# A change to a kernel

A Trainium2 kernel in Tile for eight cores. Each change is traced through the code before it is run; then its result is given, and at the end why.

## The inputs

From the reference program:

~~~python
kernel_name = 'mk_cond_resid_d4_seqx_r2_9fddeb'
~~~

The reference program's inputs, by name, type and shape, before any split over the cores:

~~~text
x: bfloat16 [4, 1024, 512]
cond_1024: bfloat16 [4, 512]
L1_cond_Wx: bfloat16 [512, 2048]
L1_cond_Wh: bfloat16 [512, 2048]
L1_cond_b: bfloat16 [2048]
L2_cond_W_f: bfloat16 [512, 512]
L2_cond_b_f: bfloat16 [512]
L2_cond_W_i: bfloat16 [512, 512]
L2_cond_b_i: bfloat16 [512]
L2_cond_W_h: bfloat16 [512, 512]
L2_cond_b_h: bfloat16 [512]
L3_cond_Wx: bfloat16 [512, 2048]
L3_cond_Wh: bfloat16 [512, 2048]
L3_cond_b: bfloat16 [2048]
~~~

## The kernel

This version passes the check below. Lines that stand in the diff are not repeated here, as marked.

~~~python
from concourse import mybir
import concourse.bass as bass
from concourse.masks import make_identity
from concourse.replica_groups import get_cc_xor_peer_info
ACT = mybir.ActivationFunctionType
OP = mybir.AluOpType
AX = mybir.AxisListType
BF = mybir.dt.bfloat16
# ... lines 9 to 15 stand in the diff
def input_shard_spec():
    return {}
def prefix_tree(eng, v, keep=lambda i: i):
    s = 1
    while s < 1024:
        a, c = v[:, 2 * s - 1::2 * s], v[:, s - 1::2 * s]
        keep(eng.tensor_tensor(out=a, in0=a, in1=c, op=OP.add))
        s *= 2
    s = 256
    while s >= 1:
        a, c = v[:, 3 * s - 1::2 * s], v[:, 2 * s - 1:1024 - s:2 * s]
        keep(eng.tensor_tensor(out=a, in0=a, in1=c, op=OP.add))
        s //= 2
def sequential(tc, ins, out):
    nc = tc.nc
    x, cond = ins["x"], ins["cond_1024"]
    with tc.sbuf_pool(name="seq", bufs=1) as sb, tc.psum_pool(name="seq_ps", bufs=2) as ps:
        ident = sb.tile([128, 128], BF, name="s_ident")
        make_identity(nc, ident[:])
        iota = sb.tile([128, 1024], F32, name="s_iota")
        nc.gpsimd.iota(iota[:], pattern=[[1, 1024]], base=0, channel_multiplier=0, allow_small_or_imprecise_dtypes=True)
        ones = sb.tile([128, 1024], F32, name="s_ones")
        nc.vector.memset(ones[:], 1.0)
        rows = sb.tile([128, 128], BF, name="s_rows")
        nc.vector.memset(rows[:], 0.0)
        nc.sync.dma_start(out=rows[0:16, :], in_=cond.rearrange("b (k p) -> (b k) p", p=128))
        nc.sync.dma_start(out=rows[16:32, :], in_=ins["L1_cond_b"].rearrange("(k p) -> k p", p=128))
        nc.sync.dma_start(out=rows[32:48, :], in_=ins["L3_cond_b"].rearrange("(k p) -> k p", p=128))
        for g, nm in enumerate(("L2_cond_b_f", "L2_cond_b_i", "L2_cond_b_h")):
            nc.sync.dma_start(out=rows[48 + 4 * g:52 + 4 * g, :], in_=ins[nm].rearrange("(k p) -> k p", p=128))
        vec = sb.tile([128, 64], F32, name="s_vec")
        pv = ps.tile([128, 1024], BF, name="s_pt")
        nc.tensor.transpose(pv[:, 0:128], rows[:], ident[:])
# ... lines 49 to 57 stand in the diff
                    nc.tensor.transpose(pt[:, t * 128:(t + 1) * 128], xs[:, t, k * 128:(k + 1) * 128], ident[:])
                ax = sb.tile([128, 1024], F32, name="s_f0")
                pi = sb.tile([128, 1024], F32, name="s_f1")
                cum = sb.tile([128, 1024], F32, name="s_f2")
                st = sb.tile([128, 4], F32, name="s_st")
                nc.scalar.activation(ax[:], pt[:], ACT.Abs, accum_out=st[:, 0:1])
                nc.vector.reciprocal(st[:, 0:1], st[:, 0:1])
                nc.vector.tensor_scalar(out=st[:, 0:1], in0=st[:, 0:1], scalar1=2.0, scalar2=None, op0=OP.mult)
                nc.scalar.activation(pi[:], ax[:], ACT.Exp, scale=st[:, 0:1], accum_out=st[:, 1:2])
# ... lines 67 to 76 stand in the diff
            nc.sync.dma_start(out=Wx[:], in_=ins[layer + "_cond_Wx"][:, :].rearrange("(k p) n -> p k n", p=128))
            nc.sync.dma_start(out=Wh[:], in_=ins[layer + "_cond_Wh"][:, :].rearrange("(k p) n -> p k n", p=128))
            h = sb.tile([128, 4, 4], BF, name="s_h")
            c = sb.tile([128, 4, 4], F32, name="s_c")
            nc.vector.tensor_copy(h[:], h0)
            nc.vector.memset(c[:], 0.0)
            with tc.For_i(0, 1024) as t:
                xt = sb.tile([128, 4, 4], BF, name="s_xt")
                nc.vector.tensor_copy(xt[:].unsqueeze(3), X[:, :, :, bass.ds(t, 1)])
                p = ps.tile([128, 16, 4], F32, name="s_pg")
                for M in range(16):
                    for k in range(4):
                        nc.tensor.matmul(p[:, M], Wx[:, k, M * 128:(M + 1) * 128], xt[:, k], start=(k == 0), stop=False)
                    for k in range(4):
                        nc.tensor.matmul(p[:, M], Wh[:, k, M * 128:(M + 1) * 128], h[:, k], start=False, stop=(k == 3))
                a = sb.tile([128, 16, 4], F32, name="s_a")
                nc.vector.tensor_tensor(out=a[:], in0=p[:], in1=bias.unsqueeze(2).to_broadcast([128, 16, 4]), op=OP.add)
                nc.scalar.activation(a[:, 0:12], a[:, 0:12], ACT.Sigmoid)
                nc.scalar.activation(a[:, 12:16], a[:, 12:16], ACT.Tanh)
                u = sb.tile([128, 4, 4], F32, name="s_u")
                nc.vector.tensor_tensor(out=u[:], in0=a[:, 0:4], in1=a[:, 12:16], op=OP.mult)
                nc.vector.tensor_tensor(out=c[:], in0=a[:, 4:8], in1=c[:], op=OP.mult)
                nc.vector.tensor_tensor(out=c[:], in0=c[:], in1=u[:], op=OP.add)
                nc.scalar.activation(u[:], c[:], ACT.Tanh)
                nc.vector.tensor_tensor(out=h[:], in0=a[:, 8:12], in1=u[:], op=OP.mult)
                nc.vector.tensor_tensor(out=X[:, :, :, bass.ds(t, 1)], in0=xt[:].unsqueeze(3), in1=h[:].unsqueeze(3), op=OP.add)
        lstm("L1", vec[:, 16:32])
        w2 = sb.tile([128, 4, 3, 512], BF, name="s_w2")
        for g, nm in enumerate(("L2_cond_W_f", "L2_cond_W_i", "L2_cond_W_h")):
            w2r = sb.tile([128, 4, 512], BF, name="s_w2r")
            nc.sync.dma_start(out=w2r[:], in_=ins[nm][:, :].rearrange("(m p) d -> p m d", p=128))
            for k in range(4):
                pt = ps.tile([128, 1024], BF, name="s_pt")
                for m in range(4):
                    nc.tensor.transpose(pt[:, m * 128:(m + 1) * 128], w2r[:, m, k * 128:(k + 1) * 128], ident[:])
                nc.vector.tensor_copy(w2[:, k, g], pt[:, 0:512])
# ... lines 113 to 119 stand in the diff
                n = sb.tile([128, 1024], F32, name="s_f2")
                s = sb.tile([128, 1024], F32, name="s_f3")
                for c in range(2):
                    sl = slice(c * 512, (c + 1) * 512)
# ... lines 124 to 130 stand in the diff
                nc.vector.tensor_tensor(out=f[:], in0=f[:], in1=s[:], op=OP.mult)
                nc.vector.tensor_tensor(out=i_[:], in0=i_[:], in1=s[:], op=OP.mult)
                nc.vector.tensor_tensor(out=n[:], in0=n[:], in1=i_[:], op=OP.mult)
                nc.vector.tensor_scalar(out=f[:], in0=f[:], scalar1=eps[:], scalar2=None, op0=OP.add)
                nc.vector.tensor_tensor_scan(out=s[:, ::-1], data0=f[:, ::-1], data1=ones[:], initial=1.0, op0=OP.mult, op1=OP.mult)
# ... lines 136 to 153 stand in the diff
    out = outs[0]
    pid = nc.partition_id()
    half = nc.snap(pid % 2)
    b = nc.snap(pid // 2)
    partner = nc.snap(b * 2 + (1 - half))
    groups = [list(range(8))]
    with tc.sbuf_pool(name="sb", bufs=1) as sb, tc.psum_pool(name="ps", bufs=8) as ps:
        def psum(shape, dt=F32):
            t = ps.tile([128, 1024 // (1 if dt == BF else 2)], dt, name="pst", tag="g")
            n = 1
            for s in shape[1:]:
                n *= s
            ap = t[:, 0:n]
            if len(shape) == 3:
                ap = ap.rearrange("p (a b) -> p a b", a=shape[1])
            return ap
        xd = sb.tile([128, 8, 256], BF, name="xd")
        xt = sb.tile([128, 4, 512], BF, name="xt")
        rows = sb.tile([128, 128], BF, name="rows")
        nc.sync.dma_start(
            out=xd[:],
            in_=x[bass.ds(b, 1), :, bass.ds(half * 256, 256)].rearrange("o (c p) d -> p (o c) d", p=128),
        )
        nc.sync.dma_start(
            out=xt[:],
            in_=x[bass.ds(b, 1), bass.ds(half * 512, 512), :].rearrange("o (c p) d -> p (o c) d", p=128),
        )
        nc.vector.memset(rows[:], 0.0)
        nc.sync.dma_start(out=rows[0:4, :], in_=cond[bass.ds(b, 1), :].rearrange("o (k p) -> (o k) p", p=128))
        nc.sync.dma_start(out=rows[4:6, :], in_=cond[bass.ds(b, 1), bass.ds(half * 256, 256)].rearrange("o (k p) -> (o k) p", p=128))
        nc.sync.dma_start(out=rows[6:22, :], in_=ins["L1_cond_b"].rearrange("(k p) -> k p", p=128))
        rows2 = sb.tile([128, 128], BF, name="rows2")
        nc.vector.memset(rows2[:], 0.0)
        W = {}
        for nm in ("L1_cond_Wx", "L1_cond_Wh"):
            W[nm] = sb.tile([128, 4, 2048], BF, name=nm, tag=nm[3:])
            nc.sync.dma_start(out=W[nm][:], in_=ins[nm][:, :].rearrange("(k p) n -> p k n", p=128))
            if nm == "L1_cond_Wx":
                nc.sync.dma_start(out=rows2[0:16, :], in_=ins["L3_cond_b"].rearrange("(k p) -> k p", p=128))
                for g, nm2 in enumerate(("L2_cond_b_f", "L2_cond_b_i", "L2_cond_b_h")):
                    nc.sync.dma_start(out=rows2[16 + 4 * g:20 + 4 * g, :], in_=ins[nm2].rearrange("(k p) -> k p", p=128))
                w2raw = sb.tile([128, 3, 4, 512], BF, name="w2raw", tag="w2raw")
                for g, nm2 in enumerate(("L2_cond_W_f", "L2_cond_W_i", "L2_cond_W_h")):
                    nc.sync.dma_start(out=w2raw[:, g], in_=ins[nm2][:, :].rearrange("(m p) d -> p m d", p=128))
        ident = sb.tile([128, 128], BF, name="ident")
        make_identity(nc, ident[:])
        iota = sb.tile([128, 1028], F32, name="iota", tag="h0")[:, 0:1024]
        nc.gpsimd.iota(iota, pattern=[[1, 1024]], base=0, channel_multiplier=0, allow_small_or_imprecise_dtypes=True)
        ones = sb.tile([128, 1024], F32, name="ones")
        nc.vector.memset(ones[:], 1.0)
        eps = sb.tile([128, 1], F32, name="eps")
        nc.vector.memset(eps[:], 1e-8)
        first8 = sb.tile([128, 8], F32, name="first8")
        nc.vector.memset(first8[:], 0.0)
# ... lines 208 to 214 stand in the diff
        c01 = sb.tile([128, 2], F32, name="c01")
        nc.vector.memset(c01[:, 0:1], 0.0)
        nc.vector.memset(c01[:, 1:2], 1.0)
        odd = sb.tile([128, 1], F32, name="odd")
        nc.vector.tensor_copy(odd[:], c01[:, bass.ds(half, 1)])
        even = sb.tile([128, 1], F32, name="even")
        nc.vector.tensor_scalar(out=even[:], in0=odd[:], scalar1=-1.0, scalar2=1.0, op0=OP.mult, op1=OP.add)
        NX = 2 * SWEEPS
        thr_in = sb.tile([128, 2], F32, name="thr_in")
        thr_all = sb.tile([128, 8, 2], F32, name="thr_all")
        l2_in = sb.tile([128, 8], F32, name="l2_in")
# ... lines 226 to 238 stand in the diff
            s1 = sb.tile([128, 2], F32, name="s1")
            sc = sb.tile([128, 2], F32, name="sc")
            Ssum = sb.tile([128, 2], F32, name="Ssum")
            idx = sb.tile([128, 2], F32, name="idx")
            keep = tc.keep_in_program_order
            def choose(j):
                v = pi[:, j]
                keep(nc.vector.tensor_scalar(out=cum[:, j], in0=v, scalar1=Ssum[:, j:j + 1], scalar2=0.001, op0=OP.mult, op1=OP.add))
                keep(nc.vector.tensor_scalar(out=v, in0=cum[:, j], scalar1=rv[:, j:j + 1], scalar2=0.0, op0=OP.is_le, op1=OP.add, accum_out=idx[:, j:j + 1]))
                keep(nc.vector.scalar_tensor_tensor(out=v, in0=iota, scalar=idx[:, j:j + 1], in1=ax[:, j], op0=OP.is_equal, op1=OP.mult, accum_out=thr_in[:, j:j + 1]))
            for j in (1, 0):
                pt = psum([128, 1024], BF)
                for t in range(8):
                    nc.tensor.transpose(pt[:, t * 128:(t + 1) * 128], xd[:, t, j * 128:(j + 1) * 128], ident[:])
                nc.scalar.activation(ax[:, j], pt, ACT.Abs, accum_out=s1[:, j:j + 1])
                nc.vector.reciprocal(sc[:, j:j + 1], s1[:, j:j + 1])
                nc.vector.tensor_scalar(out=sc[:, j:j + 1], in0=sc[:, j:j + 1], scalar1=2.0, scalar2=None, op0=OP.mult)
            pv = psum([128, 128], BF)
            nc.tensor.transpose(pv, rows[:], ident[:])
            vec = sb.tile([128, 32], F32, name="vec")
            nc.vector.tensor_copy(vec[:], pv[:, 0:32])
            h0 = vec[:, 0:4]
            rv = vec[:, 4:6]
            bias1 = vec[:, 6:22]
            base8 = sb.tile([128, 8], F32, name="base8")
            nc.vector.memset(base8[:], 0.0)
            nc.vector.tensor_scalar(out=base8[:, 0:4], in0=h0, scalar1=even[:], scalar2=None, op0=OP.mult)
            nc.scalar.activation(pi[:, 1], ax[:, 1], ACT.Exp, scale=sc[:, 1:2], accum_out=Ssum[:, 1:2])
            prefix_tree(nc.gpsimd, pi[:, 1], keep)
# ... lines 268 to 275 stand in the diff
            for k in range(4):
                pt = psum([128, 512], BF)
                for t in range(4):
                    nc.tensor.transpose(pt[:, t * 128:(t + 1) * 128], xt[:, t, k * 128:(k + 1) * 128], ident[:])
                nc.scalar.activation(xa[:, k], pt, ACT.Abs)
                nc.scalar.activation(xT[:, k], pt, ACT.Copy)
            pv = psum([128, 128], BF)
            nc.tensor.transpose(pv, rows2[:], ident[:])
            vec2 = sb.tile([128, 32], F32, name="vec2")
            nc.scalar.activation(vec2[:], pv[:, 0:32], ACT.Copy)
            bias3 = vec2[:, 0:16]
            bf_, bi_, bh_ = vec2[:, 16:20], vec2[:, 20:24], vec2[:, 24:28]
            w2 = sb.tile([128, 4, 3, 512], BF, name="w2")
            for g in range(3):
                for k in range(4):
                    pt = psum([128, 512], BF)
                    for m in range(4):
                        nc.tensor.transpose(pt[:, m * 128:(m + 1) * 128], w2raw[:, g, m, k * 128:(k + 1) * 128], ident[:])
                    nc.scalar.activation(w2[:, k, g], pt, ACT.Copy)
            cc.wait_inc(sems[NX], inc, acquire=[thr_all[:]])
# ... lines 296 to 303 stand in the diff
            xw = sb.tile([128, 16, 512], BF, name="xw")
# ... lines 305 to 326 stand in the diff
                        squares.pop(0)()
                    while changed:
# ... lines 329 to 390 stand in the diff
                            keep(nc.vector.scalar_tensor_tensor(
# ... lines 392 to 432 stand in the diff
                nc.vector.tensor_tensor(out=d[:, 8:9], in0=d[:, 8:9], in1=d[:, 11:12], op=OP.mult)
                nc.vector.tensor_tensor(out=okay[:], in0=d[:, 8:9], in1=d[:, 9:10], op=OP.mult)
            def load3(nm):
                W[nm] = sb.tile([128, 4, 2048], BF, name=nm, tag=nm[3:])
                nc.sync.dma_start(out=W[nm][:], in_=ins[nm][:, :].rearrange("(k p) n -> p k n", p=128))
            lstm(W["L1_cond_Wx"], W["L1_cond_Wh"], bias1, 0, chk[0])
            load3("L3_cond_Wx")
# ... lines 440 to 445 stand in the diff
                for k in range(4):
                    nc.tensor.matmul(p, w2[:, k, g, m * 128:(m + 1) * 128], X[:, k], start=(k == 0), stop=(k == 3))
                return p
            def l2tile(nm, tag):
                return sb.tile([128, 512], F32, name=nm, tag=tag, bufs=2)
            gs = sb.tile([128, 4, 512], F32, name="gs", tag="xTa")
            suf4 = sb.tile([128, 4, 512], F32, name="suf4", tag="w2raw")
            infos = {}
            for m in range(4):
                fgs[m], igs[m] = l2tile("fg", f"gate{m % 2}"), l2tile("ig", f"gate{2 + m % 2}")
                nc.scalar.activation(fgs[m][:], proj(0, m), ACT.Sigmoid, bias=bf_[:, m:m + 1])
                nc.scalar.activation(igs[m][:], proj(1, m), ACT.Sigmoid, bias=bi_[:, m:m + 1])
                if m == 0:
                    keep(nc.vector.scalar_tensor_tensor(out=gs[:, m], in0=fgs[m][:], scalar=eps[:], in1=igs[m][:], op0=OP.add, op1=OP.add))
                    keep(nc.vector.reciprocal(gs[:, m], gs[:, m]))
                else:
                    keep(nc.gpsimd.tensor_tensor(out=gs[:, m], in0=fgs[m][:], in1=igs[m][:], op=OP.add))
            def ratio(m):
                keep(nc.vector.tensor_tensor(out=fgs[m][:], in0=fgs[m][:], in1=gs[:, m], op=OP.mult))
                if m == 0:
                    keep(nc.vector.tensor_scalar(out=fgs[m][:], in0=fgs[m][:], scalar1=eps[:], scalar2=None, op0=OP.add))
                else:
                    nc.scalar.activation(fgs[m][:], fgs[m][:], ACT.Identity, bias=eps[:])
            def info(m):
                infos[m] = l2tile("info", "tch" if m % 2 else "u")
                keep(nc.vector.scalar_tensor_tensor(out=infos[m][:], in0=proj(2, m), scalar=bh_[:, m:m + 1], in1=igs[m][:], op0=OP.add, op1=OP.mult))
            def products(m, between=None):
                suf = suf4[:, m]
                keep(nc.vector.tensor_tensor_scan(out=suf[:, ::-1], data0=fgs[m][:, ::-1], data1=ones[:, 0:512], initial=1.0, op0=OP.mult, op1=OP.mult))
                keep(nc.vector.tensor_tensor_scan(out=Pc[:, m], data0=fgs[m][:], data1=ones[:, 0:512], initial=1.0, op0=OP.mult, op1=OP.mult))
                if between is not None:
                    between(m)
# ... lines 478 to 484 stand in the diff
            for m in range(1, 4):
                keep(nc.scalar.activation(gs[:, m], gs[:, m], ACT.Exp, scale=-1.0))
            ratio(0)
            products(0, info)
            for m in range(1, 4):
                info(m)
            for m in range(1, 4):
                ratio(m)
                sums(m - 1)
                products(m)
            inc = bcast(l2_all[:], l2_in[:], sems[NX + 1])
            sums(3)
            cc.wait_inc(sems[NX + 1], inc, acquire=[l2_all[:]])
            pq = sb.tile([128, 8], F32, name="pq")
            nc.vector.tensor_copy(pq[:].unsqueeze(1), l2_all[:, bass.ds(partner, 1), :])
            al = sb.tile([128, 4], F32, name="al")
            be = sb.tile([128, 4], F32, name="be")
            ga = sb.tile([128, 4], F32, name="ga")
            nc.vector.tensor_scalar(out=al[:], in0=pq[:, 0:4], scalar1=even[:], scalar2=odd[:], op0=OP.mult, op1=OP.add)
            nc.vector.scalar_tensor_tensor(out=be[:], in0=pq[:, 4:8], scalar=odd[:], in1=l2_in[:, 0:4], op0=OP.mult, op1=OP.mult)
            nc.vector.tensor_scalar(out=ga[:], in0=pq[:, 0:4], scalar1=odd[:], scalar2=even[:], op0=OP.mult, op1=OP.add)
            nc.vector.tensor_tensor(out=ga[:], in0=ga[:], in1=h0, op=OP.mult)
            for sl in (slice(384, 512), slice(0, 384)):
                for m in range(4):
                    nc.scalar.activation(Pc[:, m, sl], Pc[:, m, sl], ACT.Identity, scale=ga[:, m:m + 1], bias=be[:, m:m + 1])
# ... lines 510 to 541 stand in the diff
    with tc.If(redo > 0):
        sequential(tc, ins, out)
~~~

## The check

Each version is built for the chip and then run in the instruction-level simulator with its race detector on. The run must end, and the outputs must be finite and agree with the reference within bounds. A version can fail by a data race, a semaphore race, a deadlock, NaN or inf, wrong values, a read of memory that it has not written, or a refusal by the build. The simulator fills memory that was never written with NaN and refuses most reads of bytes that still belong to an earlier tile. Tile gives a tile its slot at its first write; tiles of one tag take their slots in the order in which the code first writes them, while other ready work may be reordered; a deadlock over slots is found when the kernel is built.

## Change 1, to the kernel above

~~~diff
--- before.py
+++ after.py
@@ -9,7 +9,9 @@
 F32 = mybir.dt.float32
 SWEEPS = 4
 T = 128
-NB = 4
+BLOCKS = ((0, 128), (128, 128), (256, 128), (384, 128))
+LAST_BLOCKS = ((0, 64), (64, 64), (128, 128), (256, 128), (384, 128))
+NL = len(LAST_BLOCKS)
 POOL, SP = mybir.EngineType.Pool, mybir.EngineType.SP
 CHIP_ARMS = 128
 GATES = (0, 3, 1, 2)
@@ -49,9 +51,13 @@
         nc.vector.tensor_copy(vec[:], pv[:, 0:64])
         h0 = vec[:, 0:16].rearrange("p (b k) -> p k b", k=4)
         X = sb.tile([128, 4, 4, 1024], BF, name="s_X")
-        for b in range(4):
+        def batch(k, b):
+            return X[:, k, bass.ds(b, 1), :].rearrange("p o t -> p (o t)")
+        with tc.For_i(0, 4) as b:
             xs = sb.tile([128, 8, 512], BF, name="s_xs")
-            nc.sync.dma_start(out=xs[:], in_=x[b].rearrange("(c p) d -> p c d", p=128))
+            nc.sync.dma_start(out=xs[:], in_=x[bass.ds(b, 1)].rearrange("o (c p) d -> p (o c) d", p=128))
+            rv = sb.tile([128, 4], F32, name="s_rv")
+            nc.vector.tensor_copy(rv[:], vec[:, bass.ds(b * 4, 4)])
             for k in range(4):
                 pt = ps.tile([128, 1024], BF, name="s_pt")
                 for t in range(8):
@@ -67,10 +73,10 @@
                 nc.vector.reciprocal(st[:, 1:2], st[:, 1:2])
                 prefix_tree(nc.vector, pi[:])
                 nc.vector.tensor_scalar(out=cum[:], in0=pi[:], scalar1=st[:, 1:2], scalar2=0.001, op0=OP.mult, op1=OP.add)
-                nc.vector.tensor_scalar(out=pi[:], in0=cum[:], scalar1=vec[:, b * 4 + k:b * 4 + k + 1], scalar2=0.0, op0=OP.is_le, op1=OP.add, accum_out=st[:, 2:3])
+                nc.vector.tensor_scalar(out=pi[:], in0=cum[:], scalar1=rv[:, k:k + 1], scalar2=0.0, op0=OP.is_le, op1=OP.add, accum_out=st[:, 2:3])
                 nc.vector.scalar_tensor_tensor(out=pi[:], in0=iota[:], scalar=st[:, 2:3], in1=ax[:], op0=OP.is_equal, op1=OP.mult, accum_out=st[:, 3:4])
                 nc.vector.tensor_scalar(out=ax[:], in0=ax[:], scalar1=st[:, 3:4], scalar2=1.0, op0=OP.is_ge, op1=OP.add)
-                nc.vector.tensor_tensor(out=X[:, k, b], in0=pt[:], in1=ax[:], op=OP.mult)
+                nc.vector.tensor_tensor(out=batch(k, b), in0=pt[:], in1=ax[:], op=OP.mult)
         def lstm(layer, bias):
             Wx = sb.tile([128, 4, 2048], BF, name="s_Wx")
             Wh = sb.tile([128, 4, 2048], BF, name="s_Wh")
@@ -113,7 +119,12 @@
         eps = sb.tile([128, 1], F32, name="s_eps")
         nc.vector.memset(eps[:], 1e-8)
         hid = sb.tile([128, 4, 1024], F32, name="s_hid")
-        for b in range(4):
+        with tc.For_i(0, 4) as b:
+            xb = sb.tile([128, 4, 1024], BF, name="s_xb")
+            hb = sb.tile([128, 4], F32, name="s_rv")
+            nc.vector.tensor_copy(hb[:], vec[:, bass.ds(b * 4, 4)])
+            for k in range(4):
+                nc.vector.tensor_copy(xb[:, k], batch(k, b))
             for m in range(4):
                 f = sb.tile([128, 1024], F32, name="s_f0")
                 i_ = sb.tile([128, 1024], F32, name="s_f1")
@@ -124,7 +135,7 @@
                     for g in range(3):
                         p = ps.tile([128, 512], F32, name="s_p2")
                         for k in range(4):
-                            nc.tensor.matmul(p[:], w2[:, k, g, m * 128:(m + 1) * 128], X[:, k, b, sl], start=(k == 0), stop=(k == 3))
+                            nc.tensor.matmul(p[:], w2[:, k, g, m * 128:(m + 1) * 128], xb[:, k, sl], start=(k == 0), stop=(k == 3))
                         nc.scalar.activation((f, i_, n)[g][:, sl], p[:], ACT.Identity if g == 2 else ACT.Sigmoid, bias=vec[:, 48 + 4 * g + m:49 + 4 * g + m])
                 nc.vector.scalar_tensor_tensor(out=s[:], in0=f[:], scalar=eps[:], in1=i_[:], op0=OP.add, op1=OP.add)
                 nc.vector.reciprocal(s[:], s[:])
@@ -136,18 +147,21 @@
                 nc.vector.tensor_tensor(out=n[:], in0=n[:], in1=s[:], op=OP.mult)
                 nc.vector.tensor_tensor_scan(out=s[:], data0=ones[:], data1=n[:], initial=0.0, op0=OP.mult, op1=OP.add)
                 nc.vector.tensor_tensor_scan(out=i_[:], data0=f[:], data1=ones[:], initial=1.0, op0=OP.mult, op1=OP.mult)
-                nc.vector.scalar_tensor_tensor(out=hid[:, m], in0=i_[:], scalar=vec[:, b * 4 + m:b * 4 + m + 1], in1=s[:], op0=OP.mult, op1=OP.add)
+                nc.vector.scalar_tensor_tensor(out=hid[:, m], in0=i_[:], scalar=hb[:, m:m + 1], in1=s[:], op0=OP.mult, op1=OP.add)
             for m in range(4):
-                nc.vector.tensor_tensor(out=X[:, m, b], in0=X[:, m, b], in1=hid[:, m], op=OP.add)
+                nc.vector.tensor_tensor(out=batch(m, b), in0=xb[:, m], in1=hid[:, m], op=OP.add)
         lstm("L3", vec[:, 32:48])
-        for b in range(4):
+        with tc.For_i(0, 4) as b:
             xs = sb.tile([128, 8, 512], BF, name="s_xs")
+            xb = sb.tile([128, 4, 1024], BF, name="s_xb")
+            for k in range(4):
+                nc.vector.tensor_copy(xb[:, k], batch(k, b))
             for t in range(8):
                 pt = ps.tile([128, 1024], BF, name="s_pt")
                 for k in range(4):
-                    nc.tensor.transpose(pt[:, k * 128:(k + 1) * 128], X[:, k, b, t * 128:(t + 1) * 128], ident[:])
+                    nc.tensor.transpose(pt[:, k * 128:(k + 1) * 128], xb[:, k, t * 128:(t + 1) * 128], ident[:])
                 nc.scalar.activation(xs[:, t], pt[:, 0:512], ACT.Copy)
-            nc.sync.dma_start(out=out[b].rearrange("(c p) d -> p c d", p=128), in_=xs[:])
+            nc.sync.dma_start(out=out[bass.ds(b, 1)].rearrange("o (c p) d -> p (o c) d", p=128), in_=xs[:])
 def kernel(tc, ins, outs):
     nc = tc.nc
     x, cond = ins["x"], ins["cond_1024"]
@@ -208,7 +222,9 @@
         nc.vector.memset(first8[:, 0:1], 1.0)
         is0 = sb.tile([128, 1], F32, name="is0")
         nc.vector.tensor_copy(is0[:], first8[:, bass.ds(pid, 1)])
-        chk = [sb.tile([128, 16], F32, name=f"chk{i}") for i in range(2)]
+        chk = [sb.tile([128, 3 * NL + 2], F32, name=f"chk{i}") for i in range(2)]
+        for t in chk:
+            nc.vector.memset(t[:], 0.0)
         okay = [sb.tile([128, 1], F32, name=f"okay{i}") for i in range(2)]
         ok_all = sb.tile([128, 8, 1], F32, name="ok_all")
         bad = sb.tile([128, 1], mybir.dt.int32, name="bad")
@@ -226,13 +242,18 @@
         l2_all = sb.tile([128, 8, 8], F32, name="l2_all")
         bnd_in = sb.tile([128, NX, 8], F32, name="bnd_in")
         bnd_all = [sb.tile([128, 8, 8], F32, name=f"bnd_all{i}") for i in range(NX)]
-        osb = [sb.tile([128, 512], BF, name=f"osb{i}") for i in range(NB)]
-        oall = [sb.tile([128, 7, 512], BF, name=f"oall{i}") for i in range(NB)]
-        shared = [thr_all[:], l2_all[:], ok_all[:]] + [t[:] for t in oall] + [t[:] for t in bnd_all]
-        with tc.collective(replica_groups=groups, shared_outs=shared, sems=NX + 3 + NB) as cc:
+        osb = [sb.tile([128, 512], BF, name=f"osb{i}") for i in range(NL)]
+        obuf = [sb.tile([128, 7, 512], BF, name=f"oall{i}") for i in range(4)]
+        oall = [obuf[0][0:64], obuf[0][64:128]] + [t[:] for t in obuf[1:]]
+        shared = [thr_all[:], l2_all[:], ok_all[:]] + [t[:] for t in obuf] + [t[:] for t in bnd_all]
+        with tc.collective(replica_groups=groups, shared_outs=shared, sems=NX + 3 + NL) as cc:
             sems = list(cc.sems)
             def bcast(dst, src, sem):
                 return cc.remote_dma_broadcast_einops(dst, src, remote_sem=sem, repeat="R p f -> S p R f")
+            def warm(n, src):
+                p = psum([128, 512])
+                for _ in range(n):
+                    nc.tensor.matmul(p, ident[:], src, start=True, stop=True)
             ax = sb.tile([128, 2, 1024], F32, name="ax", tag="big0")
             pi = sb.tile([128, 2, 1024], F32, name="pi", tag="big1")
             cum = sb.tile([128, 2056], F32, name="cum", tag="c0")[:, 0:2048].rearrange("p (a b) -> p a b", a=2)
@@ -268,8 +289,11 @@
             nc.scalar.activation(pi[:, 0], ax[:, 0], ACT.Exp, scale=sc[:, 0:1], accum_out=Ssum[:, 0:1])
             keep(nc.vector.reciprocal(Ssum[:], Ssum[:]))
             prefix_tree(nc.vector, pi[:, 0], keep)
-            choose(0)
-            choose(1)
+            for j in range(2):
+                choose(j)
+                spare = sb.tile([128, 512], BF, name="spare", tag="dh", bufs=2)
+                nc.scalar.activation(spare[:], pi[:, j, 0:512], ACT.Copy)
+                warm(9 if j == 0 else 4, spare[:])
             inc = bcast(thr_all[:], thr_in[:], sems[NX])
             xTa = sb.tile([128, 8, 512], BF, name="xTa", tag="xTa")
             xT, xa = xTa[:, 0:4], xTa[:, 4:8]
@@ -296,8 +320,8 @@
             thr = sb.tile([128, 4], F32, name="thr")
             nc.vector.tensor_copy(thr[:].rearrange("p (a b) -> p a b", a=2), thr_all[:, bass.ds(b * 2, 2), :])
             X = sb.tile([128, 4, 512], BF, name="X")
-            for B in reversed(range(NB)):
-                sl = slice(B * T, (B + 1) * T)
+            for lo, n in reversed(BLOCKS):
+                sl = slice(lo, lo + n)
                 for k in range(4):
                     nc.vector.tensor_scalar(out=xa[:, k, sl], in0=xa[:, k, sl], scalar1=thr[:, k:k + 1], scalar2=1.0, op0=OP.is_ge, op1=OP.add)
                 nc.vector.tensor_tensor(out=X[:, :, sl], in0=xT[:, :, sl], in1=xa[:, :, sl], op=OP.mult)
@@ -305,22 +329,22 @@
             hbuf = [sb.tile([128, 4, 514], BF, name=f"h{i}", tag=f"h{i}") for i in range(2)]
             cbuf = [sb.tile([128, 4, 514], F32, name=f"c{i}", tag=f"c{i}") for i in range(2)]
             def lstm(Wx, Wh, bias, x0, stats, finish=None):
-                todo, changed, squares = [], [], []
-                def change(sweep, B):
+                todo, changed, squares, done = [], [], [], []
+                def change(sweep, B, lo, n):
                     hp, hn = hbuf[(sweep + 1) % 2], hbuf[sweep % 2]
-                    sl = slice(B * T + 2, B * T + 2 + T)
-                    dh = sb.tile([128, 4, T], BF, name="dh", bufs=2)
-                    tail = sweep == SWEEPS and B < 2
-                    keep((nc.vector if tail else nc.gpsimd).tensor_tensor(out=dh[:], in0=hn[:, :, sl], in1=hp[:, :, sl], op=OP.subtract))
-                    col = 4 * (sweep - SWEEPS + 1) + B
+                    sl = slice(lo + 2, lo + 2 + n)
+                    dh = sb.tile([128, 4, T], BF, name="dh", bufs=2)[:, :, 0:n]
+                    tail = sweep == SWEEPS and B < 3
+                    keep((nc.vector if tail else nc.gpsimd).tensor_tensor(out=dh, in0=hn[:, :, sl], in1=hp[:, :, sl], op=OP.subtract))
+                    col = NL * (sweep - SWEEPS + 1) + B
                     def square():
-                        sq = sb.tile([128, 4, T], BF, name="sq", bufs=2)
+                        sq = sb.tile([128, 4, T], BF, name="sq", bufs=2)[:, :, 0:n]
                         if tail:
-                            keep(nc.vector.scalar_tensor_tensor(out=sq[:], in0=dh[:], scalar=1.0, in1=dh[:], op0=OP.mult, op1=OP.mult, accum_out=stats[:, col:col + 1]))
+                            keep(nc.vector.scalar_tensor_tensor(out=sq, in0=dh, scalar=1.0, in1=dh, op0=OP.mult, op1=OP.mult, accum_out=stats[:, col:col + 1]))
                         else:
-                            keep(nc.scalar.activation(sq[:], dh[:], ACT.Square, accum_out=stats[:, col:col + 1]))
+                            keep(nc.scalar.activation(sq, dh, ACT.Square, accum_out=stats[:, col:col + 1]))
                         if sweep < SWEEPS:
-                            keep(nc.scalar.activation(sq[:], hn[:, :, sl], ACT.Square, accum_out=stats[:, 8 + B:9 + B]))
+                            keep(nc.scalar.activation(sq, hn[:, :, sl], ACT.Square, accum_out=stats[:, 2 * NL + B:2 * NL + B + 1]))
                     squares.append(square)
                 def run_checks():
                     while squares:
@@ -329,62 +353,61 @@
                         change(*changed.pop(0))
                 def ends_changed():
                     cp, cn = cbuf[(SWEEPS + 1) % 2], cbuf[SWEEPS % 2]
-                    ends = slice(T + 1, NB * T + 2, T)
-                    dc = sb.tile([128, 4, NB], F32, name="dc", bufs=2)
+                    ends = slice(T + 1, 514, T)
+                    dc = sb.tile([128, 4, 4], F32, name="dc", bufs=2)
                     keep(nc.vector.tensor_tensor(out=dc[:], in0=cn[:, :, ends], in1=cp[:, :, ends], op=OP.subtract))
-                    keep(nc.vector.scalar_tensor_tensor(out=dc[:], in0=dc[:], scalar=1.0, in1=dc[:], op0=OP.mult, op1=OP.mult, accum_out=stats[:, 12:13]))
-                    keep(nc.vector.scalar_tensor_tensor(out=dc[:], in0=cn[:, :, ends], scalar=1.0, in1=cn[:, :, ends], op0=OP.mult, op1=OP.mult, accum_out=stats[:, 13:14]))
-                def gate(sweep, B, g):
+                    keep(nc.vector.scalar_tensor_tensor(out=dc[:], in0=dc[:], scalar=1.0, in1=dc[:], op0=OP.mult, op1=OP.mult, accum_out=stats[:, 3 * NL:3 * NL + 1]))
+                    keep(nc.vector.scalar_tensor_tensor(out=dc[:], in0=cn[:, :, ends], scalar=1.0, in1=cn[:, :, ends], op0=OP.mult, op1=OP.mult, accum_out=stats[:, 3 * NL + 1:3 * NL + 2]))
+                def gate(sweep, B, lo, n, g):
                     hp = hbuf[(sweep + 1) % 2]
-                    lo = B * T
                     last = sweep == SWEEPS
-                    on_pe = last and (g in (1, 2) or B == 0)
-                    p = psum([128, 4, T])
-                    gtile = sb.tile([128, 4, T], BF, name=f"gate{g}", bufs=2)
+                    on_pe = last and (g in (1, 2) or B < 2)
+                    p = psum([128, 4, n])
+                    gtile = sb.tile([128, 4, T], BF, name=f"gate{g}", bufs=2)[:, :, 0:n]
                     for m in range(4):
                         M = g * 4 + m
                         if on_pe:
-                            nc.tensor.matmul(p[:, m], ident[:], xw[:, M, lo:lo + T], start=True, stop=False)
+                            nc.tensor.matmul(p[:, m], ident[:], xw[:, M, lo:lo + n], start=True, stop=False)
                         for k in range(4):
                             if sweep == 0:
-                                nc.tensor.matmul(p[:, m], Wx[:, k, M * 128:(M + 1) * 128], X[:, k, lo:lo + T], start=(k == 0), stop=(k == 3))
+                                nc.tensor.matmul(p[:, m], Wx[:, k, M * 128:(M + 1) * 128], X[:, k, lo:lo + n], start=(k == 0), stop=(k == 3))
                             else:
-                                nc.tensor.matmul(p[:, m], Wh[:, k, M * 128:(M + 1) * 128], hp[:, k, lo + 1:lo + 1 + T], start=(k == 0 and not on_pe), stop=(k == 3))
-                    xws = xw[:, g * 4:g * 4 + 4, lo:lo + T]
+                                nc.tensor.matmul(p[:, m], Wh[:, k, M * 128:(M + 1) * 128], hp[:, k, lo + 1:lo + 1 + n], start=(k == 0 and not on_pe), stop=(k == 3))
+                    xws = xw[:, g * 4:g * 4 + 4, lo:lo + n]
                     fn = ACT.Tanh if g == 3 else ACT.Sigmoid
                     if sweep == 0:
-                        keep(nc.vector.tensor_tensor(out=xws, in0=p, in1=bias[:, g * 4:g * 4 + 4].unsqueeze(2).to_broadcast([128, 4, T]), op=OP.add))
-                        keep(nc.scalar.activation(gtile[:], xws, fn))
+                        keep(nc.vector.tensor_tensor(out=xws, in0=p, in1=bias[:, g * 4:g * 4 + 4].unsqueeze(2).to_broadcast([128, 4, n]), op=OP.add))
+                        keep(nc.scalar.activation(gtile, xws, fn))
                     else:
                         if not on_pe:
                             keep(nc.vector.tensor_tensor(out=p, in0=p, in1=xws, op=OP.add))
-                        keep(nc.scalar.activation(gtile[:], p, fn))
+                        keep(nc.scalar.activation(gtile, p, fn))
                     return gtile
-                def update(sweep, B, u, f, o):
+                def update(sweep, B, lo, n, u, f, o):
                     hn = hbuf[sweep % 2]
                     cp, cn = cbuf[(sweep + 1) % 2], cbuf[sweep % 2]
-                    lo = B * T
                     last = sweep == SWEEPS
                     for m in range(4):
                         init = cp[:, m, lo + 1:lo + 2] if sweep > 0 else 0.0
-                        keep(nc.vector.tensor_tensor_scan(out=cn[:, m, lo + 2:lo + 2 + T], data0=f[:, m], data1=u[:, m], initial=init, op0=OP.mult, op1=OP.add))
-                    tch = sb.tile([128, 4, T], BF, name="tch", bufs=2)
-                    keep(nc.scalar.activation(tch[:], cn[:, :, lo + 2:lo + 2 + T], ACT.Tanh))
-                    keep((nc.vector if last else nc.gpsimd).tensor_tensor(out=hn[:, :, lo + 2:lo + 2 + T], in0=o[:], in1=tch[:], op=OP.mult))
-                    if B == NB - 1 and not last:
+                        keep(nc.vector.tensor_tensor_scan(out=cn[:, m, lo + 2:lo + 2 + n], data0=f[:, m], data1=u[:, m], initial=init, op0=OP.mult, op1=OP.add))
+                    tch = sb.tile([128, 4, T], BF, name="tch", bufs=2)[:, :, 0:n]
+                    keep(nc.scalar.activation(tch, cn[:, :, lo + 2:lo + 2 + n], ACT.Tanh))
+                    keep((nc.vector if last else nc.gpsimd).tensor_tensor(out=hn[:, :, lo + 2:lo + 2 + n], in0=o, in1=tch, op=OP.mult))
+                    if lo + n == 512 and not last:
                         xi = x0 + sweep
                         keep(nc.gpsimd.tensor_copy(bnd_in[:, xi, 0:4].unsqueeze(2), hn[:, :, 513:514]))
                         keep(nc.gpsimd.tensor_copy(bnd_in[:, xi, 4:8].unsqueeze(2), cn[:, :, 513:514]))
                         bcast(bnd_all[xi][:], bnd_in[:, xi], sems[xi])
                     if last:
-                        sl = slice(lo, lo + T)
-                        keep(nc.vector.tensor_tensor(out=X[:, :, sl], in0=X[:, :, sl], in1=hn[:, :, lo + 2:lo + 2 + T], op=OP.add))
+                        sl = slice(lo, lo + n)
+                        keep(nc.vector.tensor_tensor(out=X[:, :, sl], in0=X[:, :, sl], in1=hn[:, :, lo + 2:lo + 2 + n], op=OP.add))
                     if sweep >= SWEEPS - 1:
-                        changed.append((sweep, B))
+                        changed.append((sweep, B, lo, n))
                 for sweep in range(SWEEPS + 1):
                     hp, cp = hbuf[(sweep + 1) % 2], cbuf[(sweep + 1) % 2]
-                    for B in reversed(range(NB)):
-                        if sweep > 0 and B == 2:
+                    last = sweep == SWEEPS
+                    for B, (lo, n) in reversed(list(enumerate(LAST_BLOCKS if last else BLOCKS))):
+                        if sweep > 0 and lo == 256:
                             xi = x0 + sweep - 1
                             cc.wait_inc(sems[xi], 16, acquire=[bnd_all[xi][:]])
                             st = sb.tile([128, 8], F32, name="st", bufs=2)
@@ -392,41 +415,47 @@
                                 out=st[:].unsqueeze(1), in0=bnd_all[xi][:, bass.ds(partner, 1), :], scalar=odd[:], in1=base8[:].unsqueeze(1), op0=OP.mult, op1=OP.add))
                             keep(nc.vector.tensor_copy(hp[:, :, 1:2], st[:, 0:4].unsqueeze(2)))
                             keep(nc.vector.tensor_copy(cp[:, :, 1:2], st[:, 4:8].unsqueeze(2)))
-                        last = sweep == SWEEPS
-                        i_ = gate(sweep, B, 0)
-                        g_ = gate(sweep, B, 3)
-                        if last and B == 0:
+                        i_ = gate(sweep, B, lo, n, 0)
+                        g_ = gate(sweep, B, lo, n, 3)
+                        if last and B < 2:
                             todo.pop()()
-                        u = sb.tile([128, 4, T], BF, name="u", bufs=2)
-                        eng = nc.vector if sweep == SWEEPS and B == 0 else nc.gpsimd
-                        keep(eng.tensor_tensor(out=u[:], in0=i_[:], in1=g_[:], op=OP.mult))
+                        u = sb.tile([128, 4, T], BF, name="u", bufs=2)[:, :, 0:n]
+                        eng = nc.vector if last and B < 2 else nc.gpsimd
+                        keep(eng.tensor_tensor(out=u, in0=i_, in1=g_, op=OP.mult))
                         if todo:
                             todo.pop()()
-                        f_ = gate(sweep, B, 1)
-                        o_ = gate(sweep, B, 2)
-                        if not (last and B == 0):
+                        while done:
+                            finish(done.pop())
+                        f_ = gate(sweep, B, lo, n, 1)
+                        o_ = gate(sweep, B, lo, n, 2)
+                        if not (last and B < 2):
                             run_checks()
                         else:
                             while squares:
                                 squares.pop(0)()
-                        todo.append(lambda a=(sweep, B, u, f_, o_): update(*a))
-                        if last and finish is not None and B < NB - 1:
-                            finish(B + 1)
+                        todo.append(lambda a=(sweep, B, lo, n, u, f_, o_): update(*a))
+                        if last and finish is not None and B < NL - 1:
+                            done.append(B + 1)
+                if finish is not None:
+                    finish(done.pop())
                 todo.pop()()
                 if finish is not None:
                     finish(0)
-                run_checks()
+                while changed:
+                    change(*changed.pop(0))
+                    while squares:
+                        squares.pop(0)()
                 ends_changed()
-                run_checks()
             def converged(stats, okay):
-                p = psum([128, 16])
-                nc.tensor.matmul(p[:, 0:14], ones[:, 0:128], stats[:, 0:14], start=True, stop=True)
+                nl = 3 * NL
+                p = psum([128, 20])
+                nc.tensor.matmul(p[:, 0:nl + 2], ones[:, 0:128], stats[:, 0:nl + 2], start=True, stop=True)
                 d = sb.tile([128, 16], F32, name="d", bufs=2)
-                nc.vector.tensor_reduce(out=d[:, 0:3], in_=p[:, 0:12].rearrange("p (a b) -> p a b", a=3), axis=AX.X, op=OP.add)
-                nc.vector.tensor_copy(d[:, 3:5], p[:, 12:14])
-                D3, D4, H4, DC, C = (d[:, i:i + 1] for i in range(5))
-                nc.vector.scalar_tensor_tensor(out=d[:, 8:9], in0=H4, scalar=2.0 ** -14, in1=D4, op0=OP.mult, op1=OP.is_ge)
-                nc.vector.scalar_tensor_tensor(out=d[:, 9:10], in0=H4, scalar=2.0 ** -16, in1=D4, op0=OP.mult, op1=OP.is_ge)
+                nc.vector.tensor_reduce(out=d[:, 0:3], in_=p[:, 0:nl].rearrange("p (a b) -> p a b", a=3), axis=AX.X, op=OP.add)
+                nc.vector.tensor_copy(d[:, 3:5], p[:, nl:nl + 2])
+                D3, D4, H3, DC, C = (d[:, i:i + 1] for i in range(5))
+                nc.vector.scalar_tensor_tensor(out=d[:, 8:9], in0=H3, scalar=2.0 ** -14, in1=D4, op0=OP.mult, op1=OP.is_ge)
+                nc.vector.scalar_tensor_tensor(out=d[:, 9:10], in0=H3, scalar=2.0 ** -16, in1=D4, op0=OP.mult, op1=OP.is_ge)
                 nc.vector.scalar_tensor_tensor(out=d[:, 10:11], in0=D3, scalar=0.25, in1=D4, op0=OP.mult, op1=OP.is_ge)
                 nc.vector.scalar_tensor_tensor(out=d[:, 11:12], in0=C, scalar=2.0 ** -12, in1=DC, op0=OP.mult, op1=OP.is_ge)
                 nc.vector.tensor_tensor(out=d[:, 9:10], in0=d[:, 9:10], in1=d[:, 10:11], op=OP.max)
@@ -440,6 +469,7 @@
             load3("L3_cond_Wh")
             Q = sb.tile([128, 4, 512], F32, name="Q", tag="big0")
             Pc = sb.tile([128, 4, 512], F32, name="Pc", tag="big1")
+            warm(8, xw[:, 0])
             fgs, igs = {}, {}
             def proj(g, m):
                 p = psum([128, 512])
@@ -478,7 +508,10 @@
                 keep(nc.gpsimd.tensor_tensor(out=infos[m][:], in0=infos[m][:], in1=gs[:, m], op=OP.mult))
                 keep(nc.gpsimd.tensor_tensor(out=infos[m][:], in0=suf, in1=infos[m][:], op=OP.mult))
                 nc.gpsimd.tensor_copy(l2_in[:, m:m + 1], suf[:, 0:1])
-                nc.scalar.activation(suf, infos[m][:], ACT.Copy, accum_out=l2_in[:, 4 + m:5 + m])
+                spare = sb.tile([128, 512], BF, name="spare", tag="dh", bufs=2)
+                keep(nc.scalar.activation(spare[:], infos[m][:], ACT.Copy, accum_out=l2_in[:, 4 + m:5 + m]))
+                if m >= 2:
+                    warm(8 if m == 2 else 6, spare[:])
             def sums(m):
                 keep(nc.vector.tensor_tensor_scan(out=Q[:, m], data0=ones[:, 0:512], data1=infos[m][:], initial=0.0, op0=OP.mult, op1=OP.add))
             keep(nc.scalar.activation(gs[:, 1:4], gs[:, 1:4], ACT.Ln, bias=eps[:]))
@@ -510,32 +543,34 @@
                     nc.vector.scalar_tensor_tensor(out=Q[:, m, sl], in0=Q[:, m, sl], scalar=al[:, m:m + 1], in1=X[:, m, sl], op0=OP.mult, op1=OP.add)
                     nc.vector.tensor_tensor(out=X[:, m, sl], in0=Q[:, m, sl], in1=Pc[:, m, sl], op=OP.add)
             def finish(B):
+                lo, n = LAST_BLOCKS[B]
                 pt = psum([128, 512], BF)
                 for k in range(4):
-                    nc.tensor.transpose(pt[:, k * 128:(k + 1) * 128], X[:, k, B * T:(B + 1) * T], ident[:])
-                nc.scalar.activation(osb[B][:], pt, ACT.Copy)
+                    nc.tensor.transpose(pt[0:n, k * 128:(k + 1) * 128], X[:, k, lo:lo + n], ident[:])
+                mine, every = osb[B][0:n], oall[B]
+                nc.scalar.activation(mine, pt[0:n], ACT.Copy)
                 sem = sems[NX + 2 + B]
-                rows_out = out.rearrange("b (h c p) d -> p (b h) c d", h=2, c=NB)[:, :, B, :]
+                rows_out = out.rearrange("b (h r) d -> r (b h) d", h=2)[lo:lo + n]
                 for arm in tc.SwitchCoreId([POOL, SP], n=CHIP_ARMS):
                     rank = arm.logical % 8
                     if rank == 0:
-                        cc.wait_entry_barrier(synchronizes=[oall[B][:]])
-                        nc.sync.dma_start(out=rows_out[:, 0], in_=osb[B][:])
+                        cc.wait_entry_barrier(synchronizes=[every])
+                        nc.sync.dma_start(out=rows_out[:, 0], in_=mine)
                         inc = sum(bin(get_cc_xor_peer_info(arm.logical + q, xor_bit=q).peer_dma_mask).count("1") for q in range(1, 8))
-                        cc.wait_inc(sem, inc, acquire=[oall[B][:]])
-                        nc.sync.dma_start(out=rows_out[:, 1:8], in_=oall[B][:])
+                        cc.wait_inc(sem, inc, acquire=[every])
+                        nc.sync.dma_start(out=rows_out[:, 1:8], in_=every)
                     else:
                         to = get_cc_xor_peer_info(arm.logical, xor_bit=rank)
                         cc.remote_dma(
-                            oall[B][:, rank - 1], osb[B][:], remote_sem=sem,
+                            every[:, rank - 1], mine, remote_sem=sem,
                             pid=to.peer_pid, routing_id=to.peer_routing_id, dma_engine_mask=to.peer_dma_mask,
                         )
             converged(chk[0], okay[0])
             lstm(W["L3_cond_Wx"], W["L3_cond_Wh"], bias3, SWEEPS, chk[1], finish)
             converged(chk[1], okay[1])
             nc.vector.tensor_tensor(out=okay[1][:], in0=okay[0][:], in1=okay[1][:], op=OP.mult)
-            inc = bcast(ok_all[:], okay[1][:], sems[NX + 2 + NB])
-            cc.wait_inc(sems[NX + 2 + NB], inc, acquire=[ok_all[:]])
+            inc = bcast(ok_all[:], okay[1][:], sems[NX + 2 + NL])
+            cc.wait_inc(sems[NX + 2 + NL], inc, acquire=[ok_all[:]])
             nc.vector.tensor_reduce(out=okay[0][:], in_=ok_all[:].rearrange("p a b -> p b a"), axis=AX.X, op=OP.min)
             nc.vector.scalar_tensor_tensor(out=bad[:], in0=okay[0][:], scalar=0.5, in1=is0[:], op0=OP.is_lt, op1=OP.mult)
             redo = nc.values_load(bad[0:1, 0:1], min_val=0, max_val=1)
~~~

### Trace

1. Hunks, in order:
- Constants: `NB` goes; `BLOCKS` (4 × 128), `LAST_BLOCKS` (64, 64, 128, 128, 128) and `NL = 5` arrive.
- `sequential`: three Python loops over `b` become `tc.For_i(0, 4)`; new tiles `s_rv`, `s_xb`; helper `batch`.
- `chk` grows to 17 columns, with a memset.
- `osb` has five tiles; `oall[0]` and `oall[1]` are partition halves of `obuf[0]`; semaphores become `NX + 3 + NL`.
- `warm`, with `spare` tiles under tag `dh`, after `choose`, before `proj` and in `sums`' neighbour code.
- `lstm`: each block carries `(lo, n)`; `finish` is deferred through `done`; the stats columns are renumbered.
- `converged`: width 17.
- `finish`: 64-row blocks, a new `rows_out` rearrange.

2. `sequential`, addressing. `vec[:, bass.ds(b * 4, 4)]` covers columns 0–3 for b=0, 8–11 for b=2 and 12–15 for b=3, all inside the 16 columns of `h0`. `rv[:, k:k + 1]` is then old column `b*4+k`. `batch(k, b)` is [128, 1024], matching `pt` and `ax`. X is already indexed by `bass.ds(t, 1)` inside a `For_i`, so the form is used on these engines.

3. Who writes `s_xb` before matmul and transpose read it? `nc.vector.tensor_copy(xb[:, k], batch(k, b))` runs for k=0..3 first, in both loops. The residual add reads `xb` and writes `batch(m, b)`, so the old X value is used once. Added size: 8192 bytes for `s_xb` and a small `s_rv`; the pool's large tiles (X 32 KiB, Wx and Wh 32, w2 12, hid 16, f0–f3 16, the rest about 30) come to some 145 KiB. Closed.

4. `chk` columns. Sweep 3 has B=0..3: columns `5*0+B` = 0..3, leaving 4. Sweep 4 has B=0..4: columns 5..9. Squares of h in sweep 3: 10..13, leaving 14. Ends: 15 and 16. Are 4 and 14 NaN? `nc.vector.memset(t[:], 0.0)` writes all 17 for both tiles. `psum([128, 20])` holds `p[:, 0:17]`, `p[:, 0:15]` splits into 3 × 5, and columns 15:17 go to `d[:, 3:5]`. Consistent.

5. Output semaphores. NX = 8: boundaries 0–7, thresholds 8, L2 9, outputs `10+B` = 10..14, okay 15; 16 are allocated. No index is shared.

6. `warm` and `spare`. `spare` is 512 × 2 = 1024 bytes, the same as `dh` (4 × 128 × 2). Its writer is the scalar engine; readers are matmuls with `ident` stationary and a [128, 512] moving operand into one F32 bank, each start and stop, so no accumulation depends on older bits. `pi[:, j, 0:512]` is fully written by `choose(j)`. `xw[:, 0]` was written in sweep 0 of L1. The PSUM result is never read, so the slot is released after the last matmul.

7. Could tag `dh` block on slots? After the two early spares, each `dh` in L1 is read by its square before two later tiles are first written. The L2 spares come after L1's last `change` and `square`. For m=0 and 1 nothing reads the spare; for m=2 and 3 only `warm` does, which needs a slot of tag `g` whose earlier owners all have readers earlier in the code. The `keep` edges follow program order as well. No cycle. Moving the Copy's output from `suf` to `spare` leaves `l2_in[:, 4 + m:5 + m]` written by the same `accum_out`.

8. `lstm`, last sweep by hand. B=4: the pop runs update(3,0), then `run_checks` makes change(3,0). B=3: the boundary wait occurs (`lo == 256`), update(4,4), square(3,0), change(4,4), done=[4]. B=2: update(4,3), `finish(4)`, square(4,4), change(4,3), done=[3]. B=1: update(4,2) before u, `finish(3)`, square(4,3), done=[2]. B=0: update(4,1), `finish(2)`, done=[1]. After: `finish(1)`, update(4,0), `finish(0)`, then change and square for (4,2), (4,1), (4,0). Each finish follows its update, and `done` is never empty at a pop. For L1, `finish` is None and nothing is appended.

9. Is an old h overwritten before its change? change(3,B) reads the buffer that sweep 4 writes; the last, change(3,0), is traced at B=4, before update(4,4). Closed.

10. Split block at lo=64: the scan takes `cp[:, m, 65:66]`, time 63 of sweep 3, written by update(3,0). Matmul reads `hp` columns 65..128. Block 0 takes column 1, written at the boundary. `p` is [128, 4, 64], 1 KiB of a bank, with the m groups sequential. Tiles cut to `[:, :, 0:n]` are written and read over the same range. `ends` is 129, 257, 385, 513: four columns, matching `dc`.

11. `finish(1)`: lo=64, n=64. The transposes write `pt[0:64, ...]`, the copy reads `pt[0:64]` into `osb[1][0:64]`; nothing reads partitions 64–127. `every` is partitions 64–127 of `obuf[0]`; source and destination start at different partitions, but it is a DMA. `rows_out` is [64, 8, 512], `[:, 1:8]` matches [64, 7, 512].

12. Do blocks 0 and 1 race in `obuf[0]`? Remote writes of block 0 land on 0–63, while rank 0's store of block 1 reads 64–127; bytes are disjoint, with semaphores 10 and 11 separate. The count is taken from the peers' engine masks; the Trainium skill says a DMA's engines follow from its slowest dimension, and 64 divides by 16 as 128 does. How `remote_dma` spreads 64 rows over a mask is not printed.

13. Cross-core waiting: rank 0 blocks in `finish(4)` at B=2, after the last boundary wait and after its own boundary broadcast, so peers need nothing more from it before sending.

14. Main-pool bytes: W 32768, oall 28672, xw 16384, gates 16384, c 16448, big 16384, w2raw and w2 24576, h 8224, xTa 8192, tch and u 8192, osb 5120, xd, xt, ones and X 16384, dh and sq 4096, the rest about 5 KB: near 206,800. The Trainium skill puts the usable size at about 208 KiB, 212,992. It fits; growth is about 1 KiB.

15. No fault was found. The riskiest new access is the half-tile remote write into `obuf[0][64:128]`, closed by `oall = [obuf[0][0:64], obuf[0][64:128]] + ...` with its own semaphore per block. Residual risk lies in builder handling of sliced shared tiles and of dynamic loops inside `tc.If`. The forecast is a pass.

Verdict before the run: it passes the check (chance of passing: 77 in 100).

### Result

The version passed the check.

## Why change 1 passed

A near version deadlocked:

~~~text
concourse.bass_interp.DeadlockException: Deadlock detected!
Tile dh_2484 (needed by I-2485, InstTensorTensor from kernel.py::338) is waiting for a slot of tag 'dh' (without tag= or offset=, a tile's tag is its name) of pool 'sb' (bufs=2); all of that tag's slots are held by dh_2480, dh_2482.
If the tiles on a line above must be live at the same time, raise bufs= for their tag or give some of them another tag.
Core 0, ins I-2487, InstTensorTensor from kernel.py::358 deadlocked waiting for instruction I-2485, InstTensorTensor from kernel.py::338 to start in instruction I-2487
[cut]
~~~

From that version to this one:

~~~diff
--- before.py
+++ after.py
@@ -442,7 +442,9 @@
                 if finish is not None:
                     finish(0)
-                run_checks()
+                while changed:
+                    change(*changed.pop(0))
+                    while squares:
+                        squares.pop(0)()
                 ends_changed()
-                run_checks()
             def converged(stats, okay):
                 nl = 3 * NL
~~~

The near version broke at the end of `lstm`. `dh` has `bufs=2`. `change` writes one `dh` and only queues its reader, `square`.

In the last sweep, `if not (last and B < 2)` skips `run_checks()` at B=1 and B=0. After the final `todo.pop()()`, `changed` therefore holds three entries: blocks 2, 1 and 0. The near version then calls `run_checks()`, which finds `squares` already empty and runs every `change` in a row. Two `dh` tiles are written with their squares still queued, and the third needs a slot.

The message says this: dh_2484 waits while dh_2480 and dh_2482 hold both slots. I-2487, by its line 358 the first instruction of `ends_changed`, waits behind I-2485. The squares that would free the slots come only in the second `run_checks()`; for these blocks `tail` puts them on the vector engine too, and `keep` holds them in program order behind both, so they cannot be moved ahead as ready work.

This version runs `change(*changed.pop(0))` and then `squares.pop(0)()` inside one loop. Each `dh` is then read before the next is written, and one slot would do.

The earlier kernel skipped only B == 0, so two entries were left at its end, which fits two slots. The rule comes from the message and from the stated Tile behaviour that tiles of one tag are first written in code order.

On a chip. No chip run of this version is shown, and a pass in the simulator leaves that open.

The trace in hindsight. Step 8 decided it: its run of the last sweep ends with "then change and square for (4,2), (4,1), (4,0)", the order that keeps two slots enough. Step 7 asserted the slot rule for `dh` without counting these three. Step 15 then named another access as riskiest.

False steps:
- Step 3, "come to some 145 KiB": its own terms, 32+32+12+16+16+30, give 138.
- Step 13, "rank 0 blocks in `finish(4)`": by default `cc.wait_inc` executes nothing and holds no engine. The later store that reads `every` waits for the count.
- Step 7, "whose earlier owners all have readers earlier in the code": the tiles of `warm(8, xw[:, 0])` and of the call at m == 2 have no reader, as step 6 itself says of `warm`; their slots are released after their last matmul, so the conclusion stands.

The result shows that step 12's 64-row sends and step 14's rounded total pass the check; it does not show how `remote_dma` spreads 64 rows over a mask.

To carry over. When a change skips more of the interleaved calls that consume a tile, count the entries left for the final drain against the tag's `bufs`, and check whether each reader is issued before the next tile of that tag is first written.
